# A change to a kernel

A Trainium2 kernel in Tile. Each change is traced through the code before it is run; then its result is given, and at the end why.

## The kernel

This version passes the check below. Parts that the changes do not touch are left out, as marked.

~~~python
from bisect import bisect_right
from contextlib import ExitStack
import concourse.bass as bass
import concourse.tile as tile
from concourse import mybir
from concourse._compat import with_exitstack
from concourse.masks import make_identity
F32 = mybir.dt.float32
F32R = mybir.dt.float32r
F16 = mybir.dt.float16
BF = mybir.dt.bfloat16
I32 = mybir.dt.int32
AF = mybir.ActivationFunctionType
ALU = mybir.AluOpType
AX = mybir.AxisListType
# ... lines 16 to 18 left out
P = 128
NEG_SLOPE = 0.2
EPS = 1e-16
LN_EPS = 1e-5
BIG = float(2**100)
NOWHERE = 1 << 13
REACH = 64
assert 2 * REACH == P
GRP = 8
class Counted:
    def __init__(self, engine):
        self.engine, self.cycles, self.done = engine, 0, []
    def add(self, i, to, moving):
        n = 1
        for k in to.shape[1:]:
            n *= k
        if moving.dtype == F32:
            n *= 4
            if to.shape[0] <= 32:
                n //= 4
        self.cycles += max(n, 64)
        self.done.append((self.cycles, i.ins.name))
        return i
    def matmul(self, to, weights, moving, **more):
        return self.add(self.engine.matmul(to, weights, moving, **more), to, moving)
    def transpose(self, to, a, unit):
        return self.add(self.engine.transpose(to, a, unit), to, a)
    def before(self, cycles):
        i = bisect_right(self.done, (cycles, "~"))
        return self.done[i - 1][1] if i else None
def _index(ap):
    return bass.IndirectOffsetOnAxis(ap=ap, axis=0)
SL = 17
CAP = SL * P
# ... lines 53 to 60 stand in the diff
CUT = 8
STEPS2 = {"first": (8.4, 9, 9.05, 11.3, 11.35, 17.4),
          "second": (16.35, 17.5, 17.55, 19.8, 19.85, 25.9),
          "f": (-4, 5),
          "marks": 3,
          "h": (26.1, 26.45, 28.4, 28.5, 34.52, 34.6, 34.62),
          "d": ((37, 38.5, 16), (43.2, 45.2, 20), (45.5, 47, 16), (51.7, 53.7, 20)),
          "second0": (13.3, 13.35, 13.4, 13.5, 13.6, 13.65),
# ... lines 69 to 75 left out
STEPS3 = {"f": -13,
          "marks": -5,
# ... lines 78 to 97 left out
):
# ... lines 99 to 105 left out
    HALF = D // 2
    l1, l2 = layers
    H1 = l1["H"]
    F1 = D // H1
    EP = 125
    ET = E // EP
    assert EP * ET == E and D % P == 0 and H1 == 4 and l2["H"] == 1 and R == 3
    RW = D + 4
    HW = RW // 2
    EARLY = 6
    GB = NB - 4
    NX = 14
    CW = F1 + 1
    LL = FRONT + E + BACK
    NK = (NB - 1) * SL + SLF
    V, S, G, T = nc.vector, nc.scalar, nc.gpsimd, Counted(nc.tensor)
    OOB = float(1 << 20)
    dram = ctx.enter_context(tc.tile_pool(name="fdram", bufs=1, space=DRAM))
    keep = ctx.enter_context(tc.tile_pool(name="keep", bufs=1))
# ... lines 125 to 134 left out
    row = keep.tile([P, P], F32, name="frow")
    G.iota(row, pattern=[[1, P]], base=0, channel_multiplier=0, allow_small_or_imprecise_dtypes=True)
    col = keep.tile([P, 1], F32, name="fcol")
    G.iota(col, pattern=[[0, 1]], base=0, channel_multiplier=1, allow_small_or_imprecise_dtypes=True)
    rel3 = keep.tile([P, R, 3], F32, name="rel3")
    for r in range(R):
        V.memset(rel3[:, r, :], float(r))
    starts = keep.tile([1, 3, 32], I32, name="starts")
# ... lines 143 to 148 left out
    V.tensor_copy(cols[:, 0:1], col)
    bad = keep.tile([1, 2], F32, name="bad")
    oidx = keep.tile([P, 1], I32, name="oidx")
    flag = keep.tile([1, 1], I32, name="flag")
    ridx = keep.tile([P, NB, SL], I32, name="ridx")
    rfirst = keep.tile([P, len(first_rows), SL], I32, name="rfirst")
    dl = keep.tile([P, NB, SL], F32, name="fdl")
# ... lines 156 to 160 left out
    PIECES1 = [(0, i * HW, HW) for i in range(4)] + [(1, 0, HW), (1, HW, WB - HW)]
    PIECES2 = [(i * HW, min(HW, 2 * (D + R) - i * HW)) for i in range(4)]
# ... lines 163 to 171 left out
    class Buffers:
        def __init__(self, more):
            w = [("W", i) for i in range(R * DT)]
            self.waiting = w[:DT] + [("x", b) for b in range(2)]
            for m in range(DT // 2, R * DT // 2):
                self.waiting += w[2 * m:2 * m + 2] + [("T", 2 * m), ("T", 2 * m + 1)]
            self.waiting.append(("x", 2))
# ... lines 179 to 184 left out
        def free(self, *key):
            self.spare.append(self.at.pop(key))
            self.go()
        def go(self):
            while self.waiting and (self.spare or self.waiting[0][0] == "x"):
                kind, i = key = self.waiting.pop(0)
                if kind == "x" and i < 2:
                    x_load(i, share[6 + 2 * i])
                    continue
                if kind == "x":
# ... lines 195 to 199 left out
                    continue
# ... lines 201 to 207 left out
    def x_load(b, row):
        xs[b] = row[:, :D]
# ... lines 210 to 215 left out
    def prepare(work, pools, wide, half):
        def tile_(dt):
            return work.tile([EP, ET], dt, name="e", bufs=6)
        di, si, ti = tile_(I32), tile_(I32), tile_(I32)
# ... lines 220 to 235 left out
        V.tensor_scalar(dB, di, BIG, None, op0=ALU.mult)
# ... lines 237 to 247 left out
        V.scalar_tensor_tensor(rx, si, float(R), ti, op0=ALU.mult, op1=ALU.add)
# ... lines 249 to 294 left out
    def weights_kq(buf, work, psum, kqr, kqs, split, piece, rows_out, more):
# ... lines 296 to 302 left out
        def turn(m):
# ... lines 304 to 322 left out
            for c in (range(2) if m != 2 else (1, 0)):
                i = 2 * m + c
                hi, lo = (w[:, :, :F1] for w in heads(t + c, r))
                own = buf["W", i].rearrange("p (h f) -> p h f", h=H1)
# ... lines 327 to 382 left out
    def base(b):
        return SLF + (b - 1) * SL if b else 0
    def slots(b):
        return SL if b else SLF
# ... lines 387 to 463 left out
        to, n = ((D, 4), (RW + D, 2))[c]
# ... lines 465 to 484 left out
        to = tab1[b * P * R:(b + 1) * P * R, :].rearrange("(p r) f -> p r f", r=R)
# ... lines 486 to 500 left out
    def phase1(pre, work, psum, left, due, more):
        st = a_st
# ... lines 503 to 526 left out
        def c_next(b):
# ... lines 528 to 530 left out
            lim = work.tile([P, 1], F32, name="lim", bufs=2)
            V.tensor_scalar(lim, n, float(P), float(N), op0=ALU.add, op1=ALU.min)
            V.tensor_scalar(m, nx, 1.0 / BIG, lim, op0=ALU.mult, op1=ALU.min)
            own = work.tile([P, 1], F32, name="own", bufs=2)
# ... lines 535 to 544 left out
            low = work.tile([P, 1], I32, name="low", bufs=2)
# ... lines 546 to 548 left out
        def a_last():
# ... lines 550 to 553 left out
            V.tensor_single_scalar(more[:, 1:2], n_all[0:1, NB - 2:NB - 1], float(N - P), op=ALU.is_gt)
# ... lines 555 to 564 left out
        def a_q(b):
            s = st[b]
            a = 0
            for t in s["parts"]:
                n = min(t.shape[-1], CAP - a)
                V.tensor_scalar(t[:, :n], t[:, :n], cols[:, b:b + 1], None, op0=ALU.is_equal)
                a += n
        def a_oh(b):
            s = st[b]
            s["oh"] = work.tile([P, SL, R * 3], F32, name="oh", bufs=2)
            V.tensor_tensor(s["oh"], rel[:, b, :, None].to_broadcast([P, SL, R * 3]),
                            rel3.rearrange("p r s -> p (r s)")[:, None, :].to_broadcast([P, SL, R * 3]),
                            op=ALU.is_equal)
        def a_q2(b):
            s = st[b]
# ... lines 580 to 582 left out
            for j in range(SL):
                T.matmul(pq[:, j // hs, (j % hs) * nq:(j % hs + 1) * nq], s["sT"][j],
                         s["q"], start=True, stop=True)
            s["pq"] = pq
        def a_q3(b):
            s = st[b]
# ... lines 589 to 592 left out
            for c in range(2):
                n = min(hs, SL - c * hs)
                V.tensor_tensor(tq[:, c * hs:c * hs + n],
                                pq[:, c, :n * nq].rearrange("p (j h k) -> p j h k", j=n, h=H1),
                                s["oh"][:, c * hs:c * hs + n, None, :].to_broadcast([P, n, H1, R * 3]), op=ALU.mult)
            V.tensor_reduce(pall[:, b], tq, AX.X, ALU.add)
# ... lines 599 to 617 left out
        def w_load(i):
            if i == 0:
                for s, name in ((0, "k"), (1, "q")):
                    nc.sync.dma_start(kq2[:, s, :], l2[name].rearrange("f h -> h f").to_broadcast([P, D]))
            r, t = divmod(i, DT)
# ... lines 623 to 625 left out
        def w_split(i):
            w = w2.pop(i)
            r, t = divmod(i, DT)
# ... lines 629 to 632 left out
            for s in range(2):
                j = work.tile([P, D], BF, name="w2j", bufs=1)
                V.scalar_tensor_tensor(j, w, 1.0, kq2[:, s, :], op0=ALU.mult, op1=ALU.mult,
# ... lines 636 to 644 left out
        def when(n, f, *a):
            ev.setdefault(n, []).append((f, a))
# ... lines 647 to 677 left out
        for p, (r, f, n) in enumerate(((0, 0, HW), (0, HW, D - HW), (1, 0, HW), (1, HW, D - HW))):
# ... lines 679 to 681 left out
        for n in range(2, max(max(ev), 6 * NB) + 1):
# ... lines 683 to 687 left out
            while len(due) > (n < 6 * NB - EARLY - 1):
                d_row(outs[len(outs_used) % len(outs)], work, *due.pop(0))
                outs_used.append(0)
    def w2_rows():
        return extra.rearrange("p n f -> p (n f)")[:, :DT * D].rearrange("p (t f) -> p t f", t=DT)
    def w2_load(i):
        t, p = divmod(64 * i, P)
        nc.sync.dma_start(w2_rows()[p:p + 64, t], l2["W"][WHOLE, 64 * i:64 * i + 64, :])
    def phase2(work, psum):
        bias1 = work.tile([P, F1], F32, name="fbias1", bufs=1)
        def bias_load():
            for h in range(H1):
                nc.sync.dma_start(bias1[32 * h:32 * h + 32],
                                  l1["b"][None, h * F1:(h + 1) * F1].to_broadcast([32, F1]))
# ... lines 702 to 712 left out
        st = {}
        blk = {}
        landed = {}
        def row_at(k):
            t, i = ring[k % len(ring)]
            return t[:, i, :]
        def gather(k):
            b, j = slot(k)
            i = gather_rows(row_at(k), tab1, b, j)
            paced(i, 2, b, j, -5.5)
# ... lines 723 to 731 stand in the diff
            nc.sync.dma_start(f[:H1 * (e - a)], at(ed_d, 3, a * P - REACH - 1, [[P, e - a], [0, H1], [1, W3 + 1]],
                                                   start(b, regs)))
        def alpha(b, u):
            if u == 0:
                st["a", b] = work.tile([P, SL, H1], F32, name="a", bufs=2)
            a = st["a", b]
            i, e = (0, CUT + 1) if u == 0 else (CUT + 1, slots(b))
            for i_, e_, g in stretches(ring, lambda j: base(b) + j, i, e):
                key = g.rearrange("p n (h f) -> p n h f", h=H1)[:, :, :, F1]
                V.tensor_add(a[:, i_:e_], pall[:, b, i_:e_], key)
                V.memset(key, 1.0)
            V.scalar_tensor_tensor(als[b % 2][:, 1 + i:1 + e], a[:, i:e], NEG_SLOPE, a[:, i:e], op0=ALU.mult, op1=ALU.max)
            al, to = als[b % 2], near[b % 2]
            n = max(i, 1)
            V.tensor_copy(to[:REACH, n - 1:e - 1], al[:REACH, 1 + n:1 + e])
            n = min(e, SL - 1)
            V.tensor_copy(to[P - REACH:, 1 + i:1 + n], al[P - REACH:, 1 + i:1 + n])
# ... lines 749 to 755 stand in the diff
            a, e_ = part(b, u)
            n = H1 * (e_ - a)
            pa, f = st["pa", b, u], st.pop(("f", b, u))[:n]
            F = work.tile([H1 * (SL - CUT), W3], F32, name="F", bufs=1)[:n]
            V.tensor_tensor_scan(F, f[:, 0:W3], pa[:n, P - REACH:2 * P + REACH], -3e38, op0=ALU.add, op1=ALU.max)
            B = work.tile([H1 * (SL - CUT), P + REACH], F32, name="B", bufs=1)[:n]
            V.tensor_tensor_scan(B[:, ::-1], f[:, REACH + 1:W3 + 1][:, ::-1], F[:, REACH:][:, ::-1], -3e38,
                                 op0=ALU.add, op1=ALU.max)
            e = st["e", b, u] = work.tile([H1 * (SL - CUT), P], F32, name="e", bufs=2)[:n]
            V.tensor_sub(e, pa[:n, P:2 * P], B[:, :P])
            S.activation(e, e, AF.Exp)
        def back(b, u):
            e = st.pop(("e", b, u))
# ... lines 769 to 820 stand in the diff
        to2, part2 = (pall[:, c * 7:(c + 1) * 7].rearrange("p b j h -> p (b j h)")[:, :NB * SL].rearrange(
            "p (b j) -> p b j", b=NB) for c in range(2))
        def moves():
            V.tensor_scalar(first_row, n_all[:, :NB], float(R), None, op0=ALU.mult)
            V.tensor_sub(moved[:, 1:], first_row[:, :NB - 1], first_row[:, 1:])
            V.tensor_single_scalar(moved[:, 1:], moved[:, 1:], float(P * R), op=ALU.add)
            V.tensor_copy(to2, ridx)
        def move(b):
            V.tensor_scalar(part2, ridx, first_row[:, b:b + 1], moved[:, b:b + 1], op0=ALU.is_ge, op1=ALU.mult)
            V.tensor_add(to2, to2, part2)
            if b == NB - 1:
                V.tensor_scalar(rfirst, to2[:, :len(first_rows)], NP * R - 1, None, op0=ALU.min)
        def moved_all():
# ... lines 834 to 849 stand in the diff
            s["ey"] = ey.rearrange("p c (w f) -> p (c w) f", w=2)[:, :, :F1]
            S.activation(s["ey"], s["y"], AF.Exp)
        def busy(n):
            po = banks[0]
            for _ in range(n):
                T.matmul(po[:, :P], ident, ident, start=True, stop=True)
        def turned(s, c):
            if c == 0:
                for t in range(4):
                    T.transpose(s["pt"][:, 0, t * P:(t + 1) * P], s["y"][:, t, :P], ident)
                return
            for t in range(2):
                T.transpose(s["pt"][:, 1, t * P:(t + 1) * P], s["rest"][:, t * P:(t + 1) * P], ident)
# ... lines 863 to 876 left out
        def low_parts(s, c):
# ... lines 878 to 882 left out
            for (to, rest), (high, _) in zip(rests(s, 1), rests(s, 0)):
# ... lines 884 to 908 left out
        def d_products(b):
            s = blk[b]
            hT = s["hT"]
            for p, (f, n) in enumerate(PIECES2):
                po = s["po", p] = banks[p % 2]
                i = 0
                for t in range(DT):
                    for k, w in ((0, 0), (0, 1), (1, 0)):
                        T.matmul(po[:, :n], hT[:, k, t, :], weights[0][w][:, t, f:f + n], start=(i == 0),
# ... lines 918 to 925 left out
        def d_row(b, p):
            s = blk[b]
            po = s["po", p]
            r, c = divmod(p, 2)
            n = HW if c == 0 else D + 1 - HW
            S.copy(rows[r][:, c * HW:c * HW + n], po[:, :n])
            if b == NB - 1:
                f = slice(c * HW, (c + 1) * HW)
# ... lines 934 to 936 left out
        def d_tail(b, p):
            s = blk[b]
            po = s.pop(("po", p))
            n = D + 1 - HW
            if p == 1:
                t = tails[b % 2]
                V.tensor_copy(t[:, 0:1], po[:, n:n + 1])
                V.tensor_copy(q2f[:, b, 0:2], po[:, n + 1:n + 3])
                nc.sync.dma_start(s["rows"][:, WHOLE, D:], t)
            if p == 3:
                V.tensor_copy(q2f[:, b, 2:3], po[:, n:n + 1])
# ... lines 948 to 953 stand in the diff
        late = 15
        when(base(late), moves)
        for i in range(NB - 1):
            when(base(late) + STEPS2["move"] + i * (NB - 1 - late) * SL / (NB - 2), move, i + 1)
        when(NK + 1, moved_all)
        for b in range(NB):
            at_0 = base(b + 1) - SL
            when(max(at_0 + STEPS2["marks"], 0.5), marks, b)
            for u, name in enumerate(("first", "second")):
                when(max(at_0 + STEPS2["f"][u], 0.1 + 0.1 * u), f_load, b, u)
                for d, f in zip(STEPS2[name], (alpha, turn, scan, back, weigh, sums)):
                    if b > 0:
                        when(at_0 + d, f, b, u)
                if b == 0:
                    for d, f in zip(STEPS2["second0" if u else name], (alpha, turn, scan, back, weigh, sums)):
                        if u == 1 or f is not sums:
                            when(d, f, b, u)
                    if u == 0:
                        for i, d in enumerate(STEPS2["sums0"]):
                            when(d, sums, b, u, i)
# ... lines 974 to 976 left out
            for i, (a, e, m) in enumerate(STEPS2["d"]):
# ... lines 978 to 984 left out
            assert n == 72
        ev += [(k, -1, gather, (k,)) for k in range(NK)]
        ev += [(NK + 12, len(ev) + b, x_load3, (b,)) for b in range(len(xbs))]
        for i in range(D // 64):
            when(base(NB - 1) + STEPS2["w2"] + 0.3 * i, w2_load, i)
        for k, _, f, a in sorted(ev, key=lambda e: e[:2]):
# ... lines 991 to 993 left out
    def phase3(work, psum):
# ... lines 995 to 1004 left out
        blk = {b: {} for b in range(NB)}
        st = {}
# ... lines 1007 to 1010 left out
        def places(b):
            w = [list(x) for x in NARROW[:slots(b)]]
            w[-1] += range(w[-1][-1] + 1, 8)
            return [(j, x[0]) for j, x in enumerate(w)] + [(j, t) for j, x in enumerate(w) for t in x[1:]]
        def runs(b):
            o = places(b)
            a = 0
            while a < len(o):
                e, (j, t) = a, o[a]
                while e < len(o) and o[e] == (j + e - a, t):
# ... lines 1021 to 1023 left out
        def turns(b):
            o = [[x for x in sorted(places(b)) if x[1] // 2 == t] for t in range(4)]
            return [[x[i] for x in o if i < len(x)] for i in range(max(map(len, o)))]
        def row_at(k):
            t, i = ring[k % len(ring)]
            return t[:, i, :]
        near = work.tile([P, NB, SL], F32, name="near", bufs=1)
        V.tensor_single_scalar(near, dl, 255.0, op=ALU.min)
        whole = work.tile([P, 2, NB, SL], F32, name="whole", bufs=1)
        V.tensor_scalar(whole[:, 0], rel, float(WHOLE), 256.0, op0=ALU.is_equal, op1=ALU.mult)
        V.tensor_scalar(whole[:, 1], whole[:, 0], -1.0, 256.0, op0=ALU.mult, op1=ALU.add)
        for u in range(2):
            V.tensor_add(whole[:, u], whole[:, u], near)
        n_places = max(len(places(b)) for b in range(2))
        code = work.tile([P, NB, n_places], F32, name="code", bufs=1)
        for g, b in ((slice(0, 1), 0), (slice(1, NB), 1)):
            for a, e, j, t in runs(b):
                V.tensor_single_scalar(code[:, g, a:e], whole[:, t % 2, g, j:j + e - a], -16.0 * t, op=ALU.add)
        wide = [min(x[0], 6) for x in NARROW]
        asked = work.tile([P, NB, SL], F32, name="asked", bufs=1)
        V.scalar_tensor_tensor(asked, rel, 256.0, near, op0=ALU.mult, op1=ALU.add)
# ... lines 1045 to 1049 left out
        for r in range(R):
            V.tensor_single_scalar(node[:, r], row[:, :span], 256.0 * r, op=ALU.add)
# ... lines 1052 to 1055 left out
        for k in range(2):
            V.tensor_single_scalar(wanted[:, 16 * k:16 * k + 16], row[:, :16], 256.0 * k, op=ALU.add)
        half = work.tile([P, 2], F32, name="half", bufs=1)
        hi = work.tile([P, 1], I32, name="hi", bufs=1)
        V.tensor_copy(hi, col)
        V.tensor_single_scalar(hi, hi, 16, op=ALU.bitwise_and)
        V.tensor_single_scalar(half[:, 1:2], hi, 0.0, op=ALU.is_gt)
        V.tensor_single_scalar(half[:, 0:1], hi, 0.0, op=ALU.is_equal)
# ... lines 1064 to 1069 left out
        def gather(k):
            b, j = slot(k)
            i = gather_rows(row_at(k), tab2, b, j)
            paced(i, 3, b, j, 4, j % 4 == 1)
            landed[b, j] = i.ins.name
        def f_load(b):
            s = blk[b]
            s["f"] = exbuf.tile([H1 * (SL - CUT), W3 + 1], F32, name="f", bufs=2)[:SL]
# ... lines 1078 to 1083 left out
        def a_q2(b):
            s = blk[b]
            pq = s["pq"] = bank
            T.matmul(pq[:, :R * P], one, s["qd"].rearrange("p r n -> p (r n)"), start=True, stop=True)
        def a_q3(b, a, e):
# ... lines 1089 to 1092 left out
            for j in range(a, e):
# ... lines 1094 to 1096 left out
                V.scalar_tensor_tensor(junk, node[:, :, :n], asked[:, b, j:j + 1], q[:, :, n0:n0 + n],
                                       op0=ALU.is_equal, op1=ALU.mult, accum_out=s["qe"][:, j:j + 1])
        def a_alpha(b):
            s = blk[b]
            a = work.tile([P, SL], F32, name="a", bufs=2)
            for i, e, g in stretches(ring, lambda j: base(b) + j, 0, slots(b)):
                V.tensor_add(a[:, i:e], s["qe"][:, i:e], g[:, :, D])
            if slots(b) < SL:
                V.tensor_copy(a[:, slots(b):], s["qe"][:, slots(b):])
            al = als[b % 2]
            V.scalar_tensor_tensor(al[:, 1:SL + 1], a, NEG_SLOPE, a, op0=ALU.mult, op1=ALU.max)
            V.tensor_copy(next_to[b % 2][:REACH, :SL - 1], al[:REACH, 2:SL + 1])
            V.tensor_copy(next_to[b % 2][P - REACH:, 1:], al[P - REACH:, 1:SL])
        def a_turn(b):
            pa = blk[b]["pa"] = psum.tile([P, 512], F32, name="pa", bufs=1)
            T.transpose(pa[:SL, P:2 * P], als[b % 2][:, 1:SL + 1], ident)
            T.transpose(sides(pa[:SL]), next_to[b % 2], ident)
        def a_scan(b):
            s = blk[b]
            pa, f = s["pa"], s["f"]
            F = work.tile([SL, W3], F32, name="F", bufs=1)
            V.tensor_tensor_scan(F, f[:, 0:W3], pa[:SL, P - REACH:2 * P + REACH], -3e38, op0=ALU.add, op1=ALU.max)
# ... lines 1119 to 1122 left out
            V.tensor_sub(s["e"], pa[:SL, P:2 * P], B[:, :P])
# ... lines 1124 to 1126 left out
        def a_back(b):
            s = blk[b]
            T.transpose(s["pa"][:, 3 * P:3 * P + SL], s["e"], ident[:SL, :SL])
        def marks(b):
            n = len(places(b))
            o = blk[b]["marks"] = work.tile([P, 32, 32], F32, name="marks", bufs=2)
            V.tensor_tensor(o[:, :n], wanted[:, None, :].to_broadcast([P, n, 32]),
                            code[:, b, :n, None].to_broadcast([P, n, 32]), op=ALU.is_equal)
        def weigh(b):
            o = blk[b]["marks"]
            p = blk[b]["pa"][:, 3 * P:3 * P + SL]
            at_ = places(b)
            a = 0
            while a < len(at_):
                e, j = a, at_[a][0]
                while e < len(at_) and at_[e][0] == j + e - a:
                    e += 1
                u = o[:, a:e]
                V.tensor_tensor(u, u, p[:, j:j + e - a, None].to_broadcast([P, e - a, 32]), op=ALU.mult)
                a = e
        def sums(b, i):
            s = blk[b]
            if i == 0:
                s["acc"] = [psum.tile([P, 2, 512], F32, name=f"acc{u}", bufs=1) for u in range(2)]
            at_ = places(b)
            for o in turns(b)[i:i + 1]:
                for c in range(2):
                    for j, w in o:
                        u = w % 2
                        t = w // 2
                        own = [x for x in sorted(at_) if x[1] == w]
                        m = T.matmul(s["acc"][u][32 * t:32 * t + 32, c, :HALF + 2 * c], s["marks"][:, at_.index((j, w)), :],
                                     row_at(base(b) + j)[:, c * HALF:][:, :HALF + 2 * c], start=((j, w) == own[0]),
                                     stop=((j, w) == own[-1]))
                        tc.declare_no_dep(m.ins, landed[b, j], reason="the scores of this slot wait for its rows")
        def r_own(b, c):
# ... lines 1163 to 1165 left out
            S.activation(s["A"][:, c], s["acc"][0][:, c, :HALF], AF.Identity, scale=half[:, 1:2])
        def r_other(b, c):
            s = blk[b]
            V.scalar_tensor_tensor(s["A"][:, c], s["acc"][1][:, c, :HALF], half[:, 0:1], s["A"][:, c],
                                   op0=ALU.mult, op1=ALU.add)
        def r_zc(b):
            s = blk[b]
            s["z"] = work.tile([P, 2], F32, name="z", bufs=2)
            for u in range(2):
                V.tensor_copy(s["z"][:, u:u + 1], s["acc"][u][:, 1, HALF + 1:HALF + 2])
        def r_z(b):
            s = blk[b]
            for u in range(2):
                T.matmul(bank[:, 384:385], both[u], s["z"][:, u:u + 1], start=(u == 0), stop=(u == 1))
        def r_z2(b):
            s = blk[b]
            z = s["zz"] = work.tile([P, 2], F32, name="zz", bufs=2)
            V.tensor_scalar(z[:, 0:1], bank[:, 384:385], EPS, None, op0=ALU.add)
            V.scalar_tensor_tensor(z[:, 1:2], z[:, 0:1], LN_EPS, z[:, 0:1], op0=ALU.mult, op1=ALU.mult)
# ... lines 1185 to 1187 left out
        def r_plus(b, u):
            y = blk[b]["y"].rearrange("p (c f) -> p c f", c=2)
            V.scalar_tensor_tensor(y, blk[b]["acc"][u][:, :, :HALF], half[:, u:u + 1], y, op0=ALU.mult, op1=ALU.add)
        done = [row_at(k)[:, :D].bitcast(F32R) for k in range(NK - 2 * SL, NK - SL)]
# ... lines 1192 to 1198 left out
        def r_turn(b, c):
            s = blk[b]
            for t in range(3):
                T.transpose(dense[c][:, t * P:(t + 1) * P], s["A"][:, c, t * P:(t + 1) * P], ident)
        def halves(a):
            return a.rearrange("p (a s i) -> p a s i", s=2, i=16)
        def r_high(b, c):
# ... lines 1206 to 1208 left out
            f = slice(c * HALF, (c + 1) * HALF)
            S.copy(halves(s["AT"][:, f]), halves(dense[c][:, :HALF])[:, :, ::-1, :])
        def r_low(b, c):
            f = slice(c * HALF, (c + 1) * HALF)
# ... lines 1213 to 1219 left out
        def d_products(b):
            s = blk[b]
            for to, (f, n) in zip(dense, cuts):
                if split(b):
                    for i, (a, w) in enumerate(((ATs[0], w2h), (ATs[1], w2h), (ATs[0], w2l))):
                        for t in range(DT):
                            T.matmul(to[:, :n], a[:, t * P:(t + 1) * P], w[t][:, f:f + n], start=(i + t == 0),
                                     stop=(i == 2 and t == DT - 1))
                            yield
                    continue
                for t in range(DT):
                    T.matmul(to[:, :n], s["AT"][:, t * P:(t + 1) * P], w2[:, t, f:f + n], start=(t == 0),
                             stop=(t == DT - 1))
                    yield
# ... lines 1234 to 1242 stand in the diff
            V.tensor_tensor(v[0], dl, lim[:, 0, None, :].to_broadcast([P, NB, SL]), op=ALU.is_ge)
            V.tensor_tensor(v[1], dl, lim[:, 1, None, :].to_broadcast([P, NB, SL]), op=ALU.is_lt)
            V.tensor_mul(v[0], v[0], v[1])
            V.tensor_tensor(v[1], dl, own[:, :, None].to_broadcast([P, NB, SL]), op=ALU.is_lt)
            V.tensor_tensor(v[1], v[1], v[0], op=ALU.is_gt)
            out_ = work.tile([P, 1], F32, name="outside", bufs=1)
            V.tensor_reduce(out_, v[1].rearrange("p b j -> p (b j)"), AX.X, ALU.add)
            return out_
        def windows2(out_):
            T.matmul(bank[:1, 384:385], out_, rel3[:, 1, 0:1], start=True, stop=True)
# ... lines 1253 to 1276 left out
        def e_low(b):
# ... lines 1278 to 1280 left out
            s["low"] = work.tile([P, 1], F32, name="low", bufs=2)
            V.scalar_tensor_tensor(s["low"], s["mv"][:, 0:1], -1.0, sd, op0=ALU.mult, op1=ALU.mult)
        def e_out(b):
            s = blk[b]
            y = s["y"]
            if b < NB - 1:
                S.activation(y, y, AF.Identity, bias=s["low"], scale=s["sd"])
            else:
                S.activation(y[:, :HALF], y[:, :HALF], AF.Identity, bias=s["low"], scale=s["sd"])
                V.tensor_scalar(y[:, HALF:], y[:, HALF:], s["sd"], s["low"], op0=ALU.mult, op1=ALU.add)
# ... lines 1291 to 1300 left out
            stored.append(i.ins)
        ev = []
        def when(k, f, *a):
            ev.append((k, len(ev), f, a))
        for b in range(NB):
            e = base(b) + slots(b)
            t = STEPS3
            for i, (k, f, m) in enumerate(zip(t["q"], (a_q, a_q2, a_q3, a_q3), ((), (), (0, 9), (9, SL)))):
                when(max(e + k, 0.05 + 0.05 * i + 1.5 * b), f, b, *m)
            when(max(e + t["f"], 0.2 + 1.5 * b), f_load, b)
            when(max(e + t["marks"], 0.5 + 1.5 * b), marks, b)
            for k, f in zip(t["s"], (a_alpha, a_turn, a_scan, a_exp, a_back, weigh)):
                when(e + k, f, b)
            for i in range(8):
                when(e + t["s"][6] + i * t["round"], sums, b, i)
# ... lines 1316 to 1329 left out
            assert n == 2 * DT * each
# ... lines 1331 to 1338 left out
        ev.append((0.9, -1, lambda: windows2(windows()), ()))
        for k, _, f, a in sorted(ev, key=lambda e: e[:2]):
            f(*a)
    with tc.manual_schedule():
        with tc.tile_pool(name="share", bufs=1) as pool:
# ... lines 1344 to 1348 left out
            with tc.tile_pool(name="wbuf", bufs=1) as wbuf:
                weights[0] = [wbuf.tile([P, DT, WA], F32R, name=f"wa{s}") for s in "HL"]
                with tc.tile_pool(name="wrest", bufs=1) as wrest, tc.tile_pool(name="pre", bufs=1) as pre:
                    weights[1] = [wrest.tile([P, DT, WB], F32R, name=f"wb{s}") for s in "HL"]
                    due = []
                    last = [GB, GB + 2, GB + 3, GB + 1]
                    left = d_products([(b, p) for r in range(R) for b in range(2) for p in (2 * r, 2 * r + 1)]
                                      + [(b, p) for b in range(2, GB) for p in range(6)]
                                      + [(b, p) for p in range(6) for b in last], due)
                    for i in range(2):
                        edge_rows.append(pre.tile([64, P], F32, name=f"T{i}"))
# ... lines 1360 to 1362 left out
                    def more(n):
                        for _ in range(n):
# ... lines 1365 to 1367 left out
                    ) as psum:
# ... lines 1369 to 1375 left out
                        outs = [share[i][:, c * HW:(c + 1) * HW] for i in (6, 8) for c in range(2)]
                        shown = []
                        def rows_out(n):
                            while len(due) > n:
                                d_row(outs[len(shown) % 4], work, *due.pop(0))
                                shown.append(0)
# ... lines 1382 to 1387 left out
                    ) as psum:
                        pools.append(psum)
# ... lines 1390 to 1411 left out
):
# ... lines 1413 to 1419 left out
    HALF = D // 2
    EP = 125
    ET = E // EP
    assert EP * ET == E and D % P == 0
    NS = (E + NB * P) // P + 1
# ... lines 1425 to 1428 left out
    const = ctx.enter_context(tc.tile_pool(name="const", bufs=1))
# ... lines 1430 to 1434 left out
    row = const.tile([P, P], F32, name="row")
    nc.gpsimd.iota(row, pattern=[[1, P]], base=0, channel_multiplier=0,
                   allow_small_or_imprecise_dtypes=True)
    col = const.tile([P, 1], F32, name="col")
    nc.gpsimd.iota(col, pattern=[[0, 1]], base=0, channel_multiplier=1,
                   allow_small_or_imprecise_dtypes=True)
    rec = const.tile([P, NS, 4], I32, name="rec")
    dl = const.tile([P, NS], F32, name="dl")
    first = const.tile([P, NS], F32, name="first")
# ... lines 1444 to 1446 left out
    def load_weights(ly):
        H = ly["H"]
# ... lines 1449 to 1459 left out
    def attention_weights(ly, w, kq, work, psum):
        H = ly["H"]
# ... lines 1462 to 1474 left out
    def table_rows(ly, work):
        H = ly["H"]
# ... lines 1477 to 1481 left out
    def dense(ly, block, w, rows, tab, qtab, work, psum, before=None):
        H = ly["H"]
        F = D // H
        CW = HALF + H
        RW = D + 2 * H
# ... lines 1487 to 1534 left out
        blk = prep.tile([EP, ET], I32, name="blk")
        nc.vector.tensor_single_scalar(blk, dsti, 7, op=ALU.logical_shift_right)
# ... lines 1537 to 1559 left out
    def place_edges(prep, psum, erec, oh, s, cnt, below, ones):
# ... lines 1561 to 1572 left out
        base = prep.tile([EP, NB], F32, name="base")
# ... lines 1574 to 1585 left out
        to = prep.tile([EP, ET], I32, name="to")
        nc.vector.scalar_tensor_tensor(to, lo, float(NS), hi, op0=ALU.mult, op1=ALU.add)
# ... lines 1588 to 1600 left out
        last = prep.tile([P, NS], F32, name="last")
# ... lines 1602 to 1611 left out
        nc.vector.scalar_tensor_tensor(last, sb, float(P), last, op0=ALU.mult, op1=ALU.add)
        nc.vector.tensor_scalar(dest, last, col, None, op0=ALU.add)
        return scattered
    def read_slots(prep, psum, scattered):
        i = nc.gpsimd.dma_start(rec, rec_d.rearrange("(p k) c -> p k c", k=NS))
        whole = mybir.DependencyInfo(mybir.DependencyClass.Sync, mybir.DependencyReason.DATA)
        for j in scattered:
            tc.add_manual_dep(i.ins, j.name, whole, reason="every record is in place")
# ... lines 1620 to 1630 left out
    def edges(ly, tab, qtab, agg, work, psum):
        H = ly["H"]
        F = D // H
        RW = D + 2 * H
        AW = D + H if H > 1 else RW
        m_old = work.tile([P, H], F32, name="m", bufs=6)
        nc.vector.memset(m_old, 0.0)
        acc = work.tile([P, AW], F32, name="acc", bufs=5)
        nc.vector.memset(acc, 0.0)
        state = {"m": m_old, "acc": acc}
        st = {}
        def load(k):
            if k % GRP == 0:
                st["drow"] = work.tile([P, GRP, P], BF, name="drow", bufs=3)
# ... lines 1645 to 1650 left out
        def scores(k):
# ... lines 1652 to 1659 left out
            sel = work.tile([P, P], F32, name="sel", bufs=7)
            nc.vector.tensor_scalar(sel, row, dl[:, k:k + 1], None, op0=ALU.is_equal)
            s.update(al=al, sT=sT, pen=pen, sel=sel)
        def by_node(k):
            s = st[k]
            pa = psum.tile([P, H, P], F32, name="pa", bufs=2)
# ... lines 1666 to 1668 left out
            nc.tensor.matmul(pa, ident16, s["pen"][:, None, :].to_broadcast([P, H, P]), start=False, stop=True,
                             skip_group_check=True)
# ... lines 1671 to 1674 left out
            nc.vector.tensor_reduce(tm, s["pa"], AX.X, ALU.max)
# ... lines 1676 to 1699 left out
        def sums(k):
            s = st[k]
            po = psum.tile([P, 2, 512], F32, name="po", bufs=2)
            if H == 1:
                c = RW // 2
                for i in range(2):
                    nc.tensor.matmul(po[:, i, :c], s["sw"][:, 0, :], s["g"][:, i * c:(i + 1) * c],
                                     start=True, stop=True)
            else:
                c = F + 1
                for h in range(H):
                    j = h % 2
                    nc.tensor.matmul(po[:, h // 2, j * c:(j + 1) * c], s["sw"][:, h, :],
                                     s["g"][:, h * c:(h + 1) * c], start=(j == 0), stop=(j == 1),
                                     skip_group_check=True)
            s.update(po=po)
        def gather_up(k):
            s = st[k]
            acc = work.tile([P, AW], F32, name="acc", bufs=5)
# ... lines 1719 to 1744 left out
    def per_node(ly, n, a, plus, work):
        H = ly["H"]
        F = D // H
        rz = work.tile([P, H], F32, name="rz", bufs=3)
# ... lines 1749 to 1762 left out
    def tables(n, ly):
        RW = D + 2 * ly["H"]
        AW = D + ly["H"] if ly["H"] > 1 else RW
# ... lines 1766 to 1770 left out
    with tc.tile_pool(name="prep", bufs=1) as prep, tc.tile_pool(name="dwork", bufs=2) as work, tc.tile_pool(
# ... lines 1772 to 1788 left out
    with tc.tile_pool(name="ework", bufs=2) as work, tc.tile_pool(name="epsum", bufs=2, space=PSUM) as psum:
        w2, kq2 = load_weights(l2)
        edges(l1, tab1, qtab1, agg1, work, psum)
    with tc.tile_pool(name="dwork2", bufs=2) as work, tc.tile_pool(name="dpsum2", bufs=2, space=PSUM) as psum:
        bias1 = spread_bias(l1, work)
        def h_block(b):
# ... lines 1795 to 1798 left out
            low = work.tile([P, D], F32, name="low", bufs=2)
# ... lines 1800 to 1809 left out
    with tc.tile_pool(name="ework2", bufs=2) as work, tc.tile_pool(name="epsum2", bufs=2, space=PSUM) as psum:
        edges(l2, tab2, qtab2, agg2, work, psum)
    with tc.tile_pool(name="fwork", bufs=3) as work:
        bias2 = spread_bias(l2, work)
        for b in range(NB):
# ... lines 1815 to 1830 left out
            low = work.tile([P, 1], F32, name="low")
# ... lines 1832 to 1869 left out
~~~

## The check

Each version is built for the chip and then run in the instruction-level simulator with its race detector on. The run must end, and the outputs must be finite and agree with the reference within bounds. A version can fail by a data race, a semaphore race, a deadlock, NaN or inf, wrong values, a read of memory that it has not written, or a refusal by the build. The simulator fills memory that was never written with NaN and refuses most reads of bytes that still belong to an earlier tile. Tile gives a tile its slot at its first write; tiles of one tag take their slots in the order in which the code first writes them, while other ready work may be reordered; a deadlock over slots is found when the kernel is built.

## Change 1, to the kernel above

~~~diff
--- before.py
+++ after.py
@@ -53,8 +53,8 @@
 SLF = 14
 FRONT = 256
 BACK = CAP + P + 256
-WINDOW = ((0,), (0,), (0,), (0, 1), (0, 1), (1,), (1,), (1,), (1, 2), (1, 2), (2,), (2,), (2, 3), (2, 3), (3,), (3,),
-          (3,))
+REGIONS = ((0, 3), (19, 3), (41, 3), (63, 3), (82, 2), (96, 3))
+REGION = tuple(k for k, (_, n) in enumerate(REGIONS) for _ in range(n))
 NARROW = ((0,), (0, 1), (0, 1), (1, 2), (1, 2), (2,), (2, 3), (3,), (3, 4), (3, 4), (4, 5), (4, 5), (5, 6), (5, 6),
           (6, 7), (6, 7), (7,))
 WHOLE = 2
@@ -723,9 +723,28 @@
             landed[b, j] = i.ins.name
         def part(b, u):
             return (0, CUT) if u == 0 else (CUT, slots(b))
-        def places(b, u):
-            r = range(*part(b, u))
-            return [(j, WINDOW[j][0]) for j in r] + [(j, WINDOW[j][1]) for j in r if len(WINDOW[j]) > 1]
+        slot_node = work.tile([P, SL, 32], F32, name="slot_node", bufs=1)
+        share_of = work.tile([P, 4, len(REGIONS)], F32, name="share_of", bufs=1)
+        pairs = []
+        def constants():
+            low = work.tile([P, 1], I32, name="low5", bufs=1)
+            V.tensor_copy(low, col)
+            V.tensor_single_scalar(low, low, 31, op=ALU.bitwise_and)
+            V.memset(share_of, 0.0)
+            for k, (first, n) in enumerate(REGIONS):
+                w, c = divmod(first, 32)
+                j = REGION.index(k)
+                for t, (f, e) in enumerate(((c, 32), (0, c))):
+                    if f == e:
+                        continue
+                    V.tensor_copy(slot_node[:, j:j + n, f:e],
+                                  row[:, None, 32 * (w + t) + f:32 * (w + t) + e].to_broadcast([P, n, e - f]))
+                    pairs.append((w + t, k))
+                    if c == 0:
+                        V.memset(share_of[:, w, k:k + 1], 1.0)
+                    else:
+                        V.tensor_single_scalar(share_of[:, w + t, k:k + 1], low, float(c),
+                                               op=ALU.is_lt if t else ALU.is_ge)
         def f_load(b, u):
             a, e = part(b, u)
             f = st["f", b, u] = exbuf.tile([H1 * (SL - CUT), W3 + 1], F32, name="f", bufs=2)
@@ -749,7 +768,7 @@
         def turn(b, u):
             a, e = part(b, u)
             n = H1 * (e - a)
-            pa = st["pa", b, u] = psum.tile([P, 512], F32, name=f"pa{u}", bufs=1)
+            pa = st["pa", b, u] = psum.tile([P, 512], F32, name="pa", bufs=1)
             T.transpose(pa[:n, P:2 * P], als[b % 2][:, 1 + a:1 + e].rearrange("p j h -> p (j h)"), ident)
             T.transpose(sides(pa[:n]), near[b % 2][:, a:e].rearrange("p j h -> p (j h)"), ident)
         def scan(b, u):
@@ -769,52 +788,31 @@
             n = e.shape[0]
             T.transpose(st["pa", b, u][:, 3 * P:3 * P + n], e, ident[:n, :n])
         def marks(b):
-            o = st["marks", b] = work.tile([P, 24, 32], F32, name="marks", bufs=1)
-            n = 0
-            for u in range(2):
-                at_ = places(b, u)
-                i = 0
-                while i < len(at_):
-                    e, (j, t) = i, at_[i]
-                    while e < len(at_) and at_[e] == (j + e - i, t):
-                        e += 1
-                    V.tensor_tensor(o[:, n + i:n + e, :], row[:, None, 32 * t:32 * t + 32].to_broadcast([P, e - i, 32]),
-                                    dl[:, b, j:j + e - i, None].to_broadcast([P, e - i, 32]), op=ALU.is_equal)
-                    i = e
-                n += len(at_)
+            n = slots(b)
+            o = st["marks", b] = work.tile([P, SL, 32], F32, name="marks", bufs=1)
+            V.tensor_tensor(o[:, :n], slot_node[:, :n], dl[:, b, :n, None].to_broadcast([P, n, 32]), op=ALU.is_equal)
         def weigh(b, u):
-            a, e_ = part(b, u)
-            n = H1 * (e_ - a)
-            sel = st["sel", b, u] = work.tile([P, 13, H1, 32], F32, name="sel", bufs=2)
+            a, e = part(b, u)
+            n = H1 * (e - a)
+            sel = st["sel", b, u] = work.tile([P, SL - CUT, H1, 32], F32, name="sel", bufs=2)
             p = st.pop(("pa", b, u))[:, 3 * P:3 * P + n].rearrange("p (j h) -> p j h", h=H1)
-            at_ = places(b, u)
-            off = u * len(places(b, 0))
-            i = 0
-            while i < len(at_):
-                e, j = i, at_[i][0]
-                while e < len(at_) and at_[e][0] == j + e - i:
-                    e += 1
-                V.tensor_tensor(sel[:, i:e], st["marks", b][:, off + i:off + e, None, :].to_broadcast([P, e - i, H1, 32]),
-                                p[:, j - a:j - a + e - i, :, None].to_broadcast([P, e - i, H1, 32]), op=ALU.mult)
-                i = e
-        def sums(b, u, part=None):
-            if u == 0 and part != 1:
-                blk[b] = {"acc": [None, None]}
+            V.tensor_tensor(sel[:, :e - a], st["marks", b][:, a:e, None, :].to_broadcast([P, e - a, H1, 32]),
+                            p[:, :, :, None].to_broadcast([P, e - a, H1, 32]), op=ALU.mult)
+        def sums(b, u, half=None):
+            if u == 0 and half != 1:
+                blk[b] = {"acc": psum.tile([P, (len(REGIONS) + 1) // 2, 512], F32, name="acc", bufs=1)}
             acc = blk[b]["acc"]
-            every = sorted(places(b, 0)) + sorted(places(b, 1))
-            mine = places(b, u)
+            a, e = part(b, u)
             sel = st["sel", b, u]
-            n = (len(mine) + 1) // 2
-            for j, t in sorted(mine)[{None: slice(None), 0: slice(n), 1: slice(n, None)}[part]]:
-                c = t // 2
-                own = [x for x in every if x[1] // 2 == c]
-                if (j, t) == own[0]:
-                    acc[c] = psum.tile([P, 512], F32, name=f"acc{c}", bufs=1)
-                last = [x for x in every if x[1] == t][-1]
+            n = a + (e - a + 1) // 2
+            for j in range(n if half == 1 else a, n if half == 0 else e):
+                k = REGION[j]
+                c, o = divmod(k, 2)
                 for h in range(H1):
-                    i_ = T.matmul(acc[c][32 * h:32 * h + 32, t % 2 * CW:(t % 2 + 1) * CW], sel[:, mine.index((j, t)), h, :],
-                                  row_at(base(b) + j)[:, h * CW:(h + 1) * CW], start=((j, t) == own[0]),
-                                  stop=((j, t) == last), skip_group_check=True)
+                    i_ = T.matmul(acc[32 * h:32 * h + 32, c, o * CW:(o + 1) * CW], sel[:, j - a, h, :],
+                                  row_at(base(b) + j)[:, h * CW:(h + 1) * CW],
+                                  start=(j == 0 or REGION[j - 1] // 2 != c),
+                                  stop=(j == slots(b) - 1 or REGION[j + 1] != k), skip_group_check=True)
                     tc.declare_no_dep(i_.ins, landed[b, j], reason="the ones of this slot wait for its rows")
         first_row = work.tile([P, NB], F32, name="first_row", bufs=1)
         moved = work.tile([P, NB], F32, name="moved", bufs=1)
@@ -834,16 +832,32 @@
             V.tensor_copy(ridx, to2)
         def e_y(b):
             s = blk[b]
-            acc = [a[:, :HW].rearrange("p (w f) -> p w f", w=2) for a in s["acc"]]
-            rz = work.tile([P, 2, 2], F32, name="rz", bufs=2)
-            for c in range(2):
-                V.tensor_scalar(rz[:, c], acc[c][:, :, F1], EPS, None, op0=ALU.add)
+            acc = s["acc"][:, :, :HW].rearrange("p c (o f) -> p c o f", o=2)
+            k_ = REGION[slots(b) - 1] + 1
+            zs = work.tile([P, 4, len(REGIONS)], F32, name="zs", bufs=2)
+            z = work.tile([P, len(REGIONS)], F32, name="z", bufs=2)
+            rz = work.tile([P, 4], F32, name="rz", bufs=2)
+            if k_ < len(REGIONS):
+                V.memset(z, 0.0)
+            for o in range(2):
+                V.tensor_copy(z[:, o:k_:2], acc[:, :(k_ - o + 1) // 2, o, F1])
+            V.tensor_tensor(zs, share_of, z[:, None, :].to_broadcast([P, 4, len(REGIONS)]), op=ALU.mult)
+            V.tensor_reduce(rz, zs, AX.X, ALU.add)
+            V.tensor_scalar(rz, rz, EPS, None, op0=ALU.add)
             V.reciprocal(rz, rz)
+            V.tensor_tensor(zs, share_of, rz[:, :, None].to_broadcast([P, 4, len(REGIONS)]), op=ALU.mult)
             y = s["y"] = work.tile([P, 4, F1], F32, name="y", bufs=1)
             s["rest"] = work.tile([P, 2 * P], F32, name="rest", bufs=1)
-            for w in range(4):
-                V.scalar_tensor_tensor(y[:, w], acc[w // 2][:, w % 2, :F1], rz[:, w // 2, w % 2:w % 2 + 1],
-                                       bias1, op0=ALU.mult, op1=ALU.add)
+            begun = set()
+            for w, k in pairs:
+                if k >= k_:
+                    if w not in begun:
+                        V.tensor_copy(y[:, w], bias1)
+                        begun.add(w)
+                    continue
+                V.scalar_tensor_tensor(y[:, w], acc[:, k // 2, k % 2, :F1], zs[:, w, k:k + 1],
+                                       y[:, w] if w in begun else bias1, op0=ALU.mult, op1=ALU.add)
+                begun.add(w)
         def e_x(b):
             s = blk[b]
             ey = psum.tile([P, 2, 512], F32, name="pt", bufs=1)
@@ -948,6 +962,7 @@
         ev = []
         def when(k, f, *a):
             ev.append((k, len(ev), f, a))
+        when(0.2, constants)
         when(10, bias_load)
         for k, n in STEPS2["busy"]:
             when(k, busy, n)
@@ -1234,9 +1249,9 @@
         def windows():
             lim = work.tile([P, 2, SL], F32, name="lim", bufs=1)
             for j in range(SL):
-                assert {w // 2 for w in NARROW[j]} <= set(WINDOW[j])
-                V.memset(lim[:, 0, j:j + 1], 16.0 * NARROW[j][0])
-                V.memset(lim[:, 1, j:j + 1], 16.0 * NARROW[j][-1] + 16.0)
+                first = REGIONS[REGION[j]][0]
+                V.memset(lim[:, 0, j:j + 1], float(max(first, 16 * NARROW[j][0])))
+                V.memset(lim[:, 1, j:j + 1], float(min(first + 32, 16 * NARROW[j][-1] + 16)))
             own = work.tile([P, NB], F32, name="own3", bufs=1)
             V.tensor_sub(own, n_all[:, 1:NB + 1], n_all[:, :NB])
             v = [work.tile([P, NB, SL], BF, name=f"v{i}", bufs=1) for i in range(2)]
~~~

### Trace

1. What each hunk touches.
- Constants: `WINDOW` goes; `REGIONS` has six (first node, slot count) entries and `REGION` maps a slot to a region.
- Phase 2 set-up: `places` goes; `slot_node` [P,17,32], `share_of` [P,4,6], the list `pairs` and `constants()` come in.
- `turn`: PSUM tags `pa0`, `pa1` become one tag `pa`, bufs=1.
- `marks`: 17 rows instead of 24, one compare.
- `weigh`: `sel` has 9 rows instead of 13.
- `sums`: one 3-bank tile `acc` replaces `acc0` and `acc1`; new start/stop rules.
- `e_y`: new tiles `zs`, `z`, and `rz` now [P,4]; a weighted sum over regions.
- Events: `when(0.2, constants)`.
- `windows`: new limits per slot.

2. Region table. The counts 3+3+3+3+2+3 make 17 = SL, so `REGION` is 0,0,0,1,1,1,2,2,2,3,3,3,4,4,5,5,5. The spans are 0-31, 19-50, 41-72, 63-94, 82-113 and 96-127, and their union is 0-127. Block 0 has 14 slots; `REGION[13]` is 4, so `k_` is 5 there and 6 elsewhere.

3. `constants` by hand.
- Region 0: w=0, c=0. t=0 writes columns 0:32 of slots 0:3; t=1 is (0,0) and is skipped.
- Region 1: w=0, c=19. t=0 writes columns 19:32 from row[19:32]; t=1 writes columns 0:19 from row[32:51].
- Region 3: w=1, c=31. One column from row[63], then 31 columns from row[64:95].
- Region 5: w=3, c=0, so row[96:128].

Every one of the 32 columns of all 17 slots is written, and column m always holds a node congruent to m mod 32. Is `slot_node` read before it is written? `marks(0)` is at max(-3+3, 0.5) = 0.5, after 0.2; that closes it. `share_of` is memset whole before the pieces are written. The I32 `bitwise_and` and the compare into F32 have the operand forms used for `hi` and `half` in phase 3.

4. `pairs` becomes (0,0),(0,1),(1,1),(1,2),(2,2),(1,3),(2,3),(2,4),(3,4),(3,5). For region 1 the mask is low>=19 in window 0 and low<19 in window 1, which matches nodes 19-31 and 32-50. It is filled while building at 0.2, long before the first `e_y` (26.1-3 = 23.1 if the unseen event line adds `STEPS2["h"][0]` to `at_0`).

5. PSUM space. Before: pa0, pa1, acc0, acc1 at one bank each makes 4. After: `pa` 1 and `acc` 3 makes 4. `pt` and `banks` do not change. Each region pair takes 2*CW = 2*F1+2 = D/2+2 = HW columns, the slice that `e_y` rearranges, and the old accumulators held the same width in a bank. In SBUF, `sel` frees 2*4*512 = 4096 bytes and `marks` 7*128 = 896; `slot_node` takes 2176, the other new tiles a few hundred. Space shrinks.

6. Does one `pa` slot block itself? `turn(b,0)` is at +9 and its last reader `weigh(b,0)` at +11.35; `turn(b,1)` is at +17.5, its `weigh` at +19.85; the next block's `turn` is at 17+9 = 26. For block 0 the points are 9, 11.35, 13.35, 13.6, and block 1 begins at 14+9 = 23. The lifetimes never overlap in program order, so the PE waits only on earlier Vector work.

7. Does one `acc` slot block itself? `sums(b,0)` is at +17.4, `sums(b,1)` at +25.9, and the printed `e_y` reads it at about +26.1. `sums(b+1,0)` is at +34.4, later. Block 1's first is at 31.4, against 23.1 for `e_y(0)`. No cycle appears.

8. Start flags. Start holds where j==0 or the preceding slot's bank differs: j=0, 6, 12. At j=0 the four heads each clear bank 0 in their own 32-partition quadrant. Does region 1, starting at j=3 with start=False, add onto old data? The Trainium skill's PSUM page says `first_mm` clears the bits over the whole 2 KiB bank of the quadrants written, and that a later matmul without it overwrites where the bit is clear. Region 1 uses disjoint columns CW:2CW with clear bits, so j=3 overwrites and j=4, 5 add. Region 3 at j=9 and region 5 at j=14 go likewise. Stop at j=16 is short-circuited before `REGION[17]`.

9. Halves. u=0: a=0, e=8, n=4, so half 0 covers 0..3 and half 1 covers 4..7; u=1 covers 8..slots-1. The order needed for bank 1 is j=6, 7 before 8. For block 0 this rests on `STEPS2["sums0"]`, a left-out line, preceding 13.65; nothing printed contradicts it. The renamed parameter `half` frees `part`, now called as a function inside `sums`.

10. Gathered rows. `declare_no_dep` removes the direct wait on the gather. Each head's moving slice h*CW:(h+1)*CW contains the key column that `V.memset(key, 1.0)` writes after `tensor_add` read the landed row. `alpha(b,0)` handles slots 0..8, `alpha(b,1)` the rest; `sums` reads 0..7 and then 8 onward. The matmul is ordered behind the memset, hence behind the gather.

11. `weigh`: u=0 fills 8 rows, u=1 9 rows (6 in block 0); `sums` indexes j-a in 0..8. `tensor_tensor` has one PSUM input, as the PSUM page demands. `marks(b+1)` at +20 comes after `weigh(b,1)` at +19.85, so bufs=1 suffices.

12. `e_y` in block 0: z[:,0:5:2] has 3 elements from 3 banks, z[:,1:5:2] 2 from 2. Region 5's columns, unwritten there, are not read; z[5] comes from the memset. With k_=6 both copies have 3. Could NaN enter at nodes 114-127 of block 0? rz = 1/EPS = 1e16 is finite, share is 0 for region 4 there, and 0 times a finite sum is 0. Pair (3,5) is skipped since w=3 has begun. A node in two regions gets summed denominators and both sums under one 1/z; correct.

13. `windows`: the limits intersect region and `NARROW`, e.g. slot 3 gives 19..47, slot 6 41..63, slot 9 63..79, slot 16 112..128; none is empty. They are tighter than before. If an edge falls outside, the count turns nonzero; the general path that follows is left out. At about 17 edges per node slot 9 would begin near node 67 and slot 6 near 45, so the spans look centred on the data.

14. Pacing by `T.before` picks only instructions already issued, so fewer matmuls shift timing without making a cycle; `paced` itself is left out.

15. Weighing. No fault was found in the printed lines. The riskiest new access is the accumulate without start at j=3, 9, 14, closed by the bank-wide clear at j=0, 6, 12. The remaining risks are unseen users of `WINDOW` or `places`, and data outside the tighter limits. The forecast is that the version passes.

Verdict before the run: it passes the check (chance of passing: 83 in 100).

### Result

The version passed the check. It also gave the right result on a Trainium2 chip.

## Why change 1 passed

A near version read memory that it had not written, or went out of bounds:

~~~text
RuntimeError: Attempt to read data for sbuf tensor slot_node_6230 (id: 567) accessed memory that's potentially conflicting with
  - e_706 (line 218, id: 72)
  - e_840 (line 218, id: 81)
~~~

From that version to this one:

~~~diff
--- before.py
+++ after.py
@@ -963,5 +963,5 @@
         def when(k, f, *a):
             ev.append((k, len(ev), f, a))
-        when(3, constants)
+        when(0.2, constants)
         when(10, bias_load)
         for k, n in STEPS2["busy"]:
~~~

The place that could most easily have broken is the first read of `slot_node`. `marks(0)` compares it with `dl`, and its event key is `max(at_0 + STEPS2["marks"], 0.5)`. With `at_0 = base(1) - SL = 14 - 17 = -3` and `marks` equal to 3, the sum is 0, so the key is 0.5.

The events are called in the order of `sorted(ev, key=lambda e: e[:2])`. `when(0.2, constants)` therefore writes all 17 slots by 32 columns before that read is issued, and Tile's tracking orders the read behind those writes.

The near version differs only in `when(3, constants)`. There `marks(0)` at 0.5 came before any write. The message names a read of `slot_node_6230` over bytes tied to `e_706` and `e_840`, likely the `name="e"` tiles of `prepare`. `marks(1)`, at 14 + 3 = 17, would have been in time.

The rule comes from the check and its message: with few exceptions, a tile must be written, in code order, before it is read, and most reads of bytes still belonging to an earlier tile are refused. Tile derives waits from the accesses as issued; it does not move a later write ahead of an earlier read.

The passing version also gave the right result on the chip; no chip run of the near one is shown.

The trace in hindsight. Step 3 decided it: 0.5 for `marks(0)` against 0.2 for `constants`, exactly the pair the near version reverses.

Step 12 says "Pair (3,5) is skipped since w=3 has begun"; the skip comes from `if k >= k_` with 5 >= 5, and `begun` only prevents the bias copy. Step 13 says "slot 16 112..128"; the inclusive range, as for its other slots, is 112..127, the limit 128 being exclusive.

Left-out lines carried the `e_y` event time in steps 4 and 7, `STEPS2["sums0"]` in step 9, the path after the count in step 13 and `paced` in step 14. The 17 edges per node in step 13 was a guess. The result settles, for these inputs, the doubts over unseen users of `WINDOW` or `places` and the order of the halves. It does not show whether every edge lay inside the tighter limits, since the left-out path after the count may also give the right output.

To carry over. When a per-call computation is replaced by a table filled once from a sorted event list, work out the smallest key of any reader, clamps such as `max(..., 0.5)` included, and check that the filling event sorts before it.
